# A change to a kernel

A Trainium2 kernel in raw Bass. Each change is traced through the code before it is run; then its result is given, and at the end why.

## The inputs

The reference program's inputs, by name, type and shape:

~~~text
L0_attn_x: float32 [1, 4096, 256]
L0_attn_Wq: float32 [512, 256]
L0_attn_Wk: float32 [512, 256]
L0_attn_Wv: float32 [1024, 256]
L0_attn_Wa: float32 [1024, 256]
L0_attn_ba: float32 [1024]
L0_attn_Wb: float32 [8, 256]
L0_attn_bb: float32 [8]
L0_attn_Wg: float32 [1024, 256]
L0_attn_Wo: float32 [256, 1024]
L0_attn_qc_w: float32 [512, 1, 4]
L0_attn_qc_b: float32 [512]
L0_attn_kc_w: float32 [512, 1, 4]
L0_attn_kc_b: float32 [512]
L0_attn_vc_w: float32 [1024, 1, 4]
L0_attn_vc_b: float32 [1024]
L0_attn_ln_w: float32 [128]
L0_attn_ln_b: float32 [128]
L0_ffn_gate_W: float32 [8, 256]
L0_ffn_w1_e: float32 [8, 256, 1024]
L0_ffn_w3_e: float32 [8, 256, 1024]
L0_ffn_w2_e: float32 [8, 1024, 256]
L0_ffn_w1_s: float32 [8, 256, 128]
L0_ffn_w3_s: float32 [8, 256, 128]
L0_ffn_w2_s: float32 [8, 128, 256]
~~~

## The kernel

This version passes the check below. Parts that the changes do not touch are left out, as marked.

~~~python
from contextlib import ExitStack
import numpy as np
import concourse.bass as bass
from concourse import mybir
F32 = mybir.dt.float32
F32R = mybir.dt.float32r
ALU = mybir.AluOpType
ACT = mybir.ActivationFunctionType
X = mybir.AxisListType.X
ds = bass.ds
T, D = 4096, 256
H, DK, DV, KC = 8, 64, 128, 4
PR = H // 2
P = 128
DC = D // P
TT = 256
NT = T // TT
CH, HC, SL = 8, 4, 9
M = 4
SW = M * CH
NS = TT // SW
NI = H * M
E, FF = 8, 1024
NE = E + 1
FB = FF // P
SUB = TT // P
ET = 512
ES = ET // P
TH = T // 2
HT = TH // ET
RH = TH // P
YB = 4
EPS = 1e-5
SCALE = float(DK) ** -0.5
NF = 8 + 4 + 4 + 8
CR = 2
def attention(nc, io, dram, gates_all):
    ctx = ExitStack()
    with ctx:
        def sb(name, shape):
            return ctx.enter_context(nc.sbuf_tensor(name, shape, F32))
        def sem(name):
            return ctx.enter_context(nc.semaphore(name))
# ... lines 44 to 49 left out
        ba = sb("ba", [P, H])
        bb = sb("bb", [H, 1])
        lnwb = sb("lnwb", [P, 2])
        ident, mean_w = (sb(n, [P, P]) for n in ("ident", "mean_w"))
        mean_row = sb("mean_row", [P, H, H])
        sel_v = sb("sel_v", [H, H, P])
        sel_p = sb("sel_p", [H, PR, P])
        lower = sb("lower", [P, E * E])
        eps = sb("eps", [P, 1])
        own_block = sb("own_block", [P, M])
        zero = sb("zero", [P, H])
        xT = sb("xT", [P, DC, TT])
        xt = sb("xt", [P, SUB, D])
        a = sb("a", [P, H, TT])
        bv = sb("bv", [P, H, TT])
        K = sb("K", [P, PR, TT])
        QK = sb("QK", [P, PR, 2, TT])
        oT = sb("oT", [P, H, TT])
        halo = sb("halo", [P, 16, KC - 1])
        raw = sb("raw", [P, 2, KC - 1 + TT])
        acc = sb("acc", [P, 2, TT])
        sil = sb("sil", [P, 2, TT])
        beta = sb("beta", [H, TT])
        R = sb("R", [P, NI, SL * SL])
        T0 = sb("T0", [P, 2, H, M, SL])
        TE = sb("TE", [P, 2, H, M, CH])
        D0 = sb("D0", [P, 2, H, M, SL])
        Gk = sb("Gk", [P, NI, CH * CH])
        Gq = sb("Gq", [P, NI, CH * CH])
        Wd = sb("Wd", [P, NI, 2, 16])
        Wx = sb("Wx", [P, 2, H, M, 16])
        INV = sb("INV", [P, 2, H, M, 2, 16])
        inv_tmp = sb("inv_tmp", [P, NI, 2, 3])
        Nq = sb("Nq", [P, 2, NI, 48])
        PN = sb("PN", [P, NI, 48])
        kx = sb("kx", [P, 2, PR, 2, SW])
        qkx = sb("qkx", [P, 2, PR, 2, 2, SW])
        Gx = sb("Gx", [P, 2, 2, 2, 4 * SW])
        Krow = sb("Krow", [P, 2, 2, P])
        gmask = sb("gmask", [P, 4, M, CH])
        gsm = sb("gsm", [P, 4, CH])
        P1 = sb("P1", [P, H, 4, 4])
        base = sb("base", [P, H, M - 1, CH])
        XS = sb("XS", [P, 2, H, M, CH])
        XQ = sb("XQ", [P, 2, H, M - 1, CH])
        OR = sb("OR", [P, NI, CH])
        UF = sb("UF", [P, 2, H, SW])
        uT = sb("uT", [P, 2, P])
        ddT = sb("ddT", [H, P])
        S = sb("S", [P, PR, P])
        SD = sb("SD", [P, PR, P])
        sq = acc
        rstd_rows = beta
        gt = raw
        x1 = sb("x1", [P, 2, D])
        x1T = sb("x1T", [P, 2, DC, P])
        stat = sb("stat", [P, 16])
        L = sb("L", [P, SUB, E])
        big = sb("big", [P, SUB, E, E])
        big2 = sb("big2", [P, SUB, E, E])
        small = sb("small", [P, 4, SUB])
        Lp = sb("Lp", [P, SUB, E])
        bank = [ctx.enter_context(nc.psum_tensor(f"bank{i}", [P, 512], F32)) for i in range(8)]
        xb = bank[0][:, :].rearrange("p (h x i t) -> p h x i t", h=H, x=2, i=M)
        dbc = bank[0][:, :].rearrange("p (r v) -> p r v", r=PR)
        rh = bank[1][:, 0:128].rearrange("p (h x t) -> p h x t", h=H, x=2)
        CP = bank[6][:, 0:320].rearrange("p (h t s) -> p h t s", h=H, t=CH)
        Dps = bank[6][:, 320:352].rearrange("p (h i) -> p h i", h=H)
        ut_out = bank[2][:, 0:256].rearrange("p (g v) -> p g v", g=2)
        kr_out = bank[2][:, 256:512].rearrange("p (g v) -> p g v", g=2)
        upd = [bank[i][:, 0:256].rearrange("p (r v) -> p r v", r=2) for i in (3, 4)]
        tb = bank[3][:, 0:192].rearrange("p (h i t) -> p h i t", h=H, i=M - 1)
        ge_out = bank[4][:, 0:256].rearrange("p (g c) -> p g c", g=2)
        gc_out = bank[7][:, 0:128].rearrange("p (g c) -> p g c", g=2)
        dd_out = bank[4][0:H, 384:512]
        U = bank[5][:, :].rearrange("p (b h i t) -> p b h i t", b=2, h=H, i=M)
        R9 = R[:, :, :].rearrange("p n (s r) -> p n s r", s=SL)
        RH = R[:, :, :].rearrange("p (h i) e -> p h i e", h=H)
        loaded = sem("loaded")
        ready_set = sem("ready_set")
        xT_in = sem("xT_in")
        xt_in = sem("xt_in")
        stored = [sem(f"stored{i}") for i in range(2)]
        beta_logit = sem("beta_logit")
        beta_sig = sem("beta_sig")
        projected = sem("projected")
        evacuated = sem("evacuated")
        raw_in = sem("raw_in")
        tap = sem("tap")
        halo_in = sem("halo_in")
        conv_done = sem("conv_done")
        silu_done = sem("silu_done")
        beta_bc = sem("beta_bc")
        beta_used = sem("beta_used")
        key_step = sem("key_step")
        tile_in = sem("tile_in")
        kx_in, qkx_in, gx_in, krow_in, slots_in, tabs_in, dd_in, ut_in = (sem(n) for n in (
            "kx_in", "qkx_in", "gx_in", "krow_in", "slots_in", "tabs_in", "dd_in", "ut_in"))
        gc_ps, ge_ps, kr_ps, dd_ps, dbc_ps, ut_ps, rh_ps, upd_a_ps, upd_ps, rs_ps = (sem(n) for n in (
            "gc_ps", "ge_ps", "kr_ps", "dd_ps", "dbc_ps", "ut_ps", "rh_ps", "upd_a_ps", "upd_ps", "rs_ps"))
        gsm_in, xs_in, xq_in, uf_in, sd_done, st_a, st_b, or_in = (sem(n) for n in (
            "gsm_in", "xs_in", "xq_in", "uf_in", "sd_done", "st_a", "st_b", "or_in"))
        solve, filled, out_step, gm_step = sem("solve"), sem("filled"), sem("out_step"), sem("gm_step")
        decay_step, decays_in, d0_step, d0_in, w_in, inv_step, inv_in, nq_in, xo_in, o_in, uz_in = (sem(n) for n in (
            "decay_step", "decays_in", "d0_step", "d0_in", "w_in", "inv_step", "inv_in", "nq_in", "xo_in", "o_in", "uz_in"))
        g_out, gk_in, gq_in = sem("g_out"), sem("gk_in"), sem("gq_in")
        mean_ps, centred, squared, var_ps, sd_in, normed = (sem(n) for n in (
            "mean_ps", "centred", "squared", "var_ps", "sd_root", "normed"))
        rstd_in, rstd_row_in, rstd_ps = sem("rstd_in"), sem("rstd_row_in"), sem("rstd_ps")
        gate_ps, gate_in, affine, gated = (sem(n) for n in ("gate_ps", "gate_in", "affine", "gated"))
        y_ps, resid, ln_step, ln_root, x1_in = (sem(n) for n in ("y_ps", "resid", "ln_step", "ln_root", "x1_in"))
        xT_ps, x1T_in, logit_ps = (sem(n) for n in ("xT_ps", "x1T_in", "logit_ps"))
        route_step, route_max, route_exp, routed = (sem(n) for n in ("route_step", "route_max", "route_exp", "routed"))
        block = ctx.enter_context(nc.Block())
        consts = dict(wv=wv, wa=wa, wg=wg, wo=wo, wb=wb, gw=gw, ba=ba, bb=bb, lnwb=lnwb, ident=ident, mean_w=mean_w,
                      mean_row=mean_row, sel_v=sel_v, lower=lower, eps=eps)
        n_loads = len(consts) + 4 * DC + 9 + 2 + H
        @block.sync
        def _(sp):
            for name, t in consts.items():
                sp.dma_start(t.ap(), io[name]).then_inc(loaded, 16)
            for w, name in ((wq, "wq"), (wk, "wk")):
                for c in range(DC):
                    for g in range(2):
                        sp.dma_start(w[:, c, 4 * g * DK:4 * (g + 1) * DK].rearrange("p (r d) -> p r d", r=PR),
                                     io[name][:, c].rearrange("p (r g d) -> p g r d", r=PR, g=2)[:, g]).then_inc(loaded, 16)
            for f in (0, 4):
                for g in range(2):
                    for u in range(2):
                        sp.dma_start(taps[64 * g:64 * g + 64, f + 2 * u:f + 2 * u + 2], io["taps"][64 * u:64 * u + 64, f + g:f + g + 3:2]).then_inc(loaded, 16)
            sp.dma_start(taps[:, 8:16], io["taps"][:, 8:16]).then_inc(loaded, 16)
            for g in range(2):
                sp.dma_start(own_block[64 * g:64 * g + 64], io["own_pair"]).then_inc(loaded, 16)
            sp.wait_ge(ready_set, 1)
            for h in range(H):
                sp.dma_start(sel_p[h:h + 1, h // 2, 64 * (h % 2):64 * (h % 2) + 64],
                             io["sel_p"][h:h + 1, h % PR, 64 * (h // PR):64 * (h // PR) + 64]).then_inc(loaded, 16)
            for b in range(2):
                sp.sem_inc(stored[b], 32)
            sp.sem_inc(g_out, 16 * CR)
            sp.sem_inc(gk_in, 16 * CR)
            sp.sem_inc(gq_in, 16 * CR)
            def grams(n, b):
                sp.wait_ge(gsm_in, n + 1 + CR)
                sp.dma_start(dram["gd"][b].rearrange("g x r t -> r (g x) t"), gsm[:, :, :]).then_inc(g_out, 16)
                sp.wait_ge(g_out, 16 * (n + 1 + CR))
                sp.dma_start(Gk[:, :, :].rearrange("p (g n) e -> p g (n e)", g=2),
                             dram["gd"][b, :, 0].rearrange("g r t -> g (r t)").partition_broadcast(P)).then_inc(gk_in, 16)
                sp.wait_ge(nq_in, n + CR)
                sp.dma_start(Gq[:, :, :].rearrange("p (g n) e -> p g (n e)", g=2),
                             dram["gd"][b, :, 1].rearrange("g r t -> g (r t)").partition_broadcast(P)).then_inc(gq_in, 16)
            with sp.Fori(0, NT) as tile:
                sp.wait_ge(gate_ps, tile * H + 1)
                sp.dma_start(xT[:, :, :], io["xT"][:, :, ds(tile * TT, TT)]).then_inc(xT_in, 16)
                sp.dma_start(xt[:, :, :], io["x"][:, ds(tile * SUB, SUB), :]).then_inc(xt_in, 16)
                for c in range(NS):
                    grams(tile * NS + c, c % 2)
                for q in range(SUB):
                    sp.wait_ge(x1_in, tile * SUB + q + 1)
                    sp.dma_start(dram["x1"][:, ds(tile * SUB + q, 1), :], x1[:, q % 2:q % 2 + 1, :]).then_inc(stored[q % 2], 16)
                    sp.wait_ge(x1T_in, tile * SUB + q + 1)
                    sp.dma_start(dram["x1T"][:, :, ds(tile * TT + q * P, P)], x1T[:, q % 2, :, :]).then_inc(stored[q % 2], 16)
            for b in range(2):
                sp.wait_ge(stored[b], 32 * (NT * SUB // 2 + 1))
        @block.gpsimd
        def _(pool):
            for t in (sel_p[:, :, :], kx[:, :, :, :, :], qkx[:, :, :, :, :, :], Gx[:, :, :, :, :], halo[:, :, :], S[:, :, :], INV[:, :, :, :, :, :], R[:, :, :], zero[:, :]):
                pool.memset(t, 0.0).then_inc(ready_set, 1)
            pool.wait_ge(ready_set, 9)
            pool.memset(R[:, :, 0:81:10], 1.0).then_inc(ready_set, 1)
            for b in range(2):
                pool.memset(INV[:, b].rearrange("p h i k e -> p (h i k) e")[:, :, 0:16:5], 1.0).then_inc(ready_set, 1)
            pool.wait_ge(ready_set, 12)
            tt = pool.tensor_tensor
            def decays(n, b):
                pool.wait_ge(slots_in, n + 1 + CR)
                tt(R[:, :, 2:63:20], R[:, :, 1:62:20], R[:, :, 11:72:20], ALU.mult).then_inc(decay_step, 1)
                pool.wait_ge(decay_step, n * 3 + 1)
                for o in (0, 4):
                    tt(R9[:, :, o:o + 2, o + 3:o + 5], R9[:, :, o:o + 2, o + 2:o + 3].to_broadcast([P, NI, 2, 2]),
                       R9[:, :, o + 2:o + 3, o + 3:o + 5].to_broadcast([P, NI, 2, 2]), ALU.mult).then_inc(decay_step, 1)
                pool.wait_ge(decay_step, n * 3 + 3)
                tt(R9[:, :, 0:4, 5:9], R9[:, :, 0:4, 4:5].to_broadcast([P, NI, 4, 4]),
                   R9[:, :, 4:5, 5:9].to_broadcast([P, NI, 4, 4]), ALU.mult).then_inc(decays_in, 1)
            def prefixes(n, b):
                pool.wait_ge(decays_in, n + 1 + CR)
                pool.wait_ge(tabs_in, n + 1 + CR)
                for i in range(1, M):
                    if i > 1:
                        pool.wait_ge(d0_step, n * 2 + i - 1)
                    tt(D0[:, b, :, i, :], RH[:, :, i, 0:SL], D0[:, b, :, i - 1, CH:SL].to_broadcast([P, H, SL]),
                       ALU.mult).then_inc(d0_in if i == M - 1 else d0_step, 1)
            def weights(n, b):
                pool.wait_ge(gk_in, 16 * (n + 1 + CR))
                for k in range(2):
                    g = Gk[:, :, :].rearrange("p n (j t) -> p n j t", j=CH)[:, :, 4 * k:4 * k + 3, 4 * k + 1:4 * k + 4]
                    r = R9[:, :, 4 * k + 1:4 * k + 4, 4 * k + 1:4 * k + 4]
                    w = Wd[:, :, k, :].rearrange("p n (t j) -> p n j t", t=4)[:, :, 0:3, 1:4]
                    tt(w, g, r, ALU.mult).then_inc(inv_step, 1)
                g = Gk[:, :, :].rearrange("p n (j t) -> p n j t", j=CH)[:, :, 0:4, 4:8]
                tt(Wx[:, b].rearrange("p h i (t j) -> p (h i) j t", t=4), g, R9[:, :, 1:5, 4:8], ALU.mult).then_inc(w_in, 1)
            def inverses(n, b):
                w, v, m = Wd[:, :, :, :], INV[:, b].rearrange("p h i k e -> p (h i) k e"), inv_tmp
                pool.wait_ge(inv_step, n * 7 + 2)
                tt(m[:, :, :, 0:2], w[:, :, :, 9:15:5], w[:, :, :, 4:10:5], ALU.mult).then_inc(inv_step, 1)
                pool.tensor_copy(v[:, :, :, 4:15:5], w[:, :, :, 4:15:5]).then_inc(inv_step, 1)
                pool.wait_ge(inv_step, n * 7 + 4)
                tt(v[:, :, :, 8:14:5], m[:, :, :, 0:2], w[:, :, :, 8:14:5], ALU.add).then_inc(inv_step, 1)
                pool.wait_ge(inv_step, n * 7 + 5)
                tt(m[:, :, :, 0:2], w[:, :, :, 13:15], v[:, :, :, 4:9:4], ALU.mult).then_inc(inv_step, 1)
                pool.wait_ge(inv_step, n * 7 + 6)
                tt(m[:, :, :, 2], m[:, :, :, 0], m[:, :, :, 1], ALU.add).then_inc(inv_step, 1)
                pool.wait_ge(inv_step, n * 7 + 7)
                tt(v[:, :, :, 12], m[:, :, :, 2], w[:, :, :, 12], ALU.add).then_inc(inv_in, 1)
            def query_weights(n, b):
                pool.wait_ge(gq_in, 16 * (n + 1 + CR))
                g = Gq[:, :, :].rearrange("p n (j t) -> p n j t", j=CH)
                tt(Nq[:, b, :, 0:16].rearrange("p n (t j) -> p n j t", t=4), g[:, :, 0:4, 0:4], R9[:, :, 1:5, 1:5], ALU.mult)
                tt(Nq[:, b, :, 16:48].rearrange("p n (t j) -> p n j t", t=4), g[:, :, :, 4:8], R9[:, :, 1:9, 5:9], ALU.mult).then_inc(nq_in, 1)
            def zero_next(n, b):
                pool.wait_ge(ut_ps, 4 * (n - 1 + CR))
                tt(UF[:, b], zero[:, :].unsqueeze(2).to_broadcast([P, H, SW]), zero[:, :].unsqueeze(2).to_broadcast([P, H, SW]), ALU.mult).then_inc(uz_in, 1)
            def outputs(n, c, b):
                pool.wait_ge(xs_in, n + 1 + CR)
                pool.wait_ge(xq_in, 3 * (n + 1 + CR))
                tt(XS[:, b, :, 1:M, :], XS[:, b, :, 1:M, :], XQ[:, b], ALU.add).then_inc(xo_in, 1)
                pool.wait_ge(xo_in, n + 1)
                pool.wait_ge(or_in, n + 1 + CR)
                tt(oT[:, :, c * SW:(c + 1) * SW].rearrange("p h (i t) -> p h i t", i=M), OR[:, :, :].rearrange("p (h i) t -> p h i t", h=H),
                   XS[:, b], ALU.add).then_inc(o_in, 1)
            def prepare(n, b):
                zero_next(n, b)
                decays(n, b)
                prefixes(n, b)
                weights(n, b)
                inverses(n, b)
            for x in (decays_in, d0_in, w_in, inv_in, nq_in, o_in, uz_in):
                pool.sem_inc(x, CR)
            with pool.Fori(0, NT) as tile:
                pool.wait_ge(gated, tile * H + 2)
                pool.wait_ge(y_ps, tile * SUB + 1)
                n = tile * NS
                prepare(n, 0)
                query_weights(n, 0)
                for c in range(NS):
                    n, b = tile * NS + c, c % 2
                    if c + 1 < NS:
                        prepare(n + 1, 1 - b)
                    if c:
                        outputs(n - 1, c - 1, 1 - b)
                    if c + 1 < NS:
                        query_weights(n + 1, 1 - b)
                outputs(tile * NS + NS - 1, NS - 1, (NS - 1) % 2)
        @block.scalar
        def _(act):
            def conv_part(tile, f):
                e = 8 + f
                act.wait_ge(projected, tile * NF + e + 1)
                act.wait_ge(conv_done, tile * 16 + f - 1 + 2)
                act.wait_ge(silu_done, tile * 16 + f - 1 + 2)
                act.copy(raw[:, f % 2, KC - 1:], bank[e % 2][:, 0:TT]).then_inc(raw_in, 1)
                act.activation(acc[:, f % 2, :], bank[e % 2][:, 0:TT], ACT.Identity, bias=taps[:, f, KC:KC + 1],
                               scale=taps[:, f, KC - 1:KC]).then_inc(evacuated, 1)
            def silu_part(tile, f):
                act.wait_ge(conv_done, tile * 16 + f + 1 + 2)
                if f >= 4:
                    act.wait_ge(beta_used, tile * 12 + f - 4 - 1 + 2)
                dst = QK[:, f, 1, :] if f < 4 else sil[:, f % 2, :]
                act.activation(dst, acc[:, f % 2, :], ACT.Silu).then_inc(silu_done, 1)
            def expand_keys(n, c, b):
                act.wait_ge(kr_ps, n - 1 + CR)
                for half in range(2):
                    r = slice(64 * half, 64 * half + 64)
                    i = act.copy(kx[r, b, :, half, :], K[r, :, c * SW:(c + 1) * SW])
                i.then_inc(kx_in, 1)
            def expand_queries(n, c, b):
                act.wait_ge(rs_ps, n - 1 + CR)
                for half in range(2):
                    r = slice(64 * half, 64 * half + 64)
                    i = act.copy(qkx[r, b, :, half, :, :], QK[r, :, :, c * SW:(c + 1) * SW])
                i.then_inc(qkx_in, 1)
            def slots(n, c):
                act.wait_ge(nq_in, n + CR)
                act.wait_ge(d0_in, n + CR)
                act.wait_ge(inv_in, n + CR)
                act.copy(RH[:, :, :, 1:72:10], a[:, :, c * SW:(c + 1) * SW].rearrange("p h (i t) -> p h i t", i=M)).then_inc(slots_in, 1)
            def tables(n, b):
                act.wait_ge(decays_in, n + 1 + CR)
                act.wait_ge(uf_in, 4 * (n - 1 + CR))
                act.wait_ge(xq_in, 3 * (n - 1 + CR))
                act.copy(T0[:, b], RH[:, :, :, 0:SL])
                act.copy(D0[:, b, :, 0, :], RH[:, :, 0, 0:SL])
                act.copy(TE[:, b], RH[:, :, :, 17:81:9]).then_inc(tabs_in, 1)
            def cross_grams(n, b):
                act.wait_ge(ge_ps, n + 1 + CR)
                for half in range(2):
                    r = slice(64 * half, 64 * half + 64)
                    i = act.copy(Gx[r, b, :, half, :], ge_out[r, :, :])
                i.then_inc(gx_in, 1)
            def key_rows(n, b):
                act.wait_ge(kr_ps, n + 1 + CR)
                act.copy(Krow[:, b], kr_out).then_inc(krow_in, 1)
            def decay_rows(n):
                act.wait_ge(dd_ps, n + 1 + CR)
                act.copy(ddT[:, :], dd_out).then_inc(dd_in, 1)
            def rows(n, i):
                act.wait_ge(ut_ps, n * 4 + i + 1 + 4 * CR)
                act.copy(uT[:, :, :], ut_out).then_inc(ut_in, 1)
            def first(tile):
                n = tile * NS
                expand_keys(n, 0, 0)
                expand_keys(n + 1, 1, 1)
                expand_queries(n, 0, 0)
                slots(n, 0)
                tables(n, 0)
                cross_grams(n, 0)
                key_rows(n, 0)
            def step(tile, c):
                n, b = tile * NS + c, c % 2
                rows(n, 0)
                if c + 2 < NS:
                    expand_keys(n + 2, c + 2, b)
                if c + 1 < NS:
                    expand_queries(n + 1, c + 1, 1 - b)
                decay_rows(n)
                rows(n, 1)
                if c + 1 < NS:
                    slots(n + 1, c + 1)
                    cross_grams(n + 1, 1 - b)
                rows(n, 2)
                if c + 1 < NS:
                    key_rows(n + 1, 1 - b)
                    tables(n + 1, 1 - b)
                rows(n, 3)
            act.wait_ge(loaded, 16 * n_loads)
            act.wait_ge(ready_set, 12)
            for x in (kx_in, qkx_in, gx_in, krow_in, slots_in, tabs_in, dd_in):
                act.sem_inc(x, CR)
            act.sem_inc(ut_in, 4 * CR)
            act.sem_inc(silu_done, 2)
            with act.Fori(0, NT) as tile:
                act.wait_ge(beta_logit, tile + 1)
                act.activation(beta[:, :], bank[4][0:H, 0:TT], ACT.Sigmoid, bias=bb[:, :]).then_inc(beta_sig, 1)
                for e in range(H):
                    act.wait_ge(projected, tile * NF + e + 1)
                    act.activation(a[:, e, :], bank[e % 2][:, 0:TT], ACT.Sigmoid, bias=ba[:, e:e + 1]).then_inc(evacuated, 1)
                for f in range(16):
                    conv_part(tile, f)
                    if f:
                        silu_part(tile, f - 1)
                silu_part(tile, 15)
                act.wait_ge(tile_in, tile + 1)
                act.wait_ge(silu_done, tile * 16 + 16 + 2)
                first(tile)
                for c in range(NS):
                    step(tile, c)
                for h in range(H):
                    act.wait_ge(centred, tile * H + h + 1)
                    act.wait_ge(var_ps, tile * H + h - 1 + 2)
                    act.activation(sq[:, h % 2, :], oT[:, h, :], ACT.Square).then_inc(squared, 1)
                act.wait_ge(var_ps, tile * H + H + 2)
                act.activation(rstd_rows[:, :], bank[2][0:H, 0:TT], ACT.Sqrt, bias=eps[0:H, :]).then_inc(sd_in, 1)
                for h in range(H):
                    act.wait_ge(gate_ps, tile * H + h + 1 + 1)
                    act.wait_ge(gated, tile * H + h - 1 + 2)
                    act.activation(gt[:, h % 2, 0:TT], bank[4 + h % 2][:, 0:TT], ACT.Sigmoid).then_inc(gate_in, 1)
                for q in range(SUB):
                    act.wait_ge(ln_step, (tile * SUB + q) * 4 + 2)
                    act.activation(stat[:, 10:11], stat[:, 7:8], ACT.Sqrt, bias=eps[:, :]).then_inc(ln_root, 1)
                    act.wait_ge(xT_ps, tile * SUB + q + 1 + 2)
                    act.wait_ge(stored[q % 2], 32 * (tile * (SUB // 2) + q // 2 + 1))
                    act.wait_ge(logit_ps, tile * SUB + q - 1 + 2)
                    act.copy(x1T[:, q % 2], bank[0][:, 0:D].rearrange("p (c t) -> p c t", c=DC)).then_inc(x1T_in, 1)
                act.wait_ge(route_max, tile + 1)
                act.activation(Lp[:, :, :], L[:, :, :], ACT.Exp).then_inc(route_exp, 1)
        @block.tensor
        def _(pe):
            mm, tr = pe.matmul, pe.transpose
            def project(out, w, e):
                for c in range(DC):
                    i = mm(out, w[:, c, e * P:(e + 1) * P], xT[:, c, :], start=c == 0, stop=c == DC - 1)
                return i
            def block_grams(n, c, b):
                pe.wait_ge(kx_in, n + 1 + CR)
                pe.wait_ge(gsm_in, n + CR)
                for p in range(PR):
                    i = mm(gc_out[64 * (p % 2):64 * (p % 2) + 64, p // 2, :].rearrange("p (x t) -> p x t", x=2),
                           kx[:, b, p].rearrange("p g t -> p (g t)"), QK[:, p, :, c * SW:(c + 1) * SW], start=True, stop=True)
                i.then_inc(gc_ps, 1)
            def cross_grams(n, b):
                pe.wait_ge(qkx_in, n + 1 + CR)
                pe.wait_ge(gx_in, n + CR)
                for p in range(PR):
                    i = mm(ge_out[64 * (p % 2):64 * (p % 2) + 64, p // 2, :],
                           kx[:, b, p].rearrange("p g t -> p (g t)"), qkx[:, b, p].rearrange("p g x t -> p (g x t)"), start=True, stop=True)
                i.then_inc(ge_ps, 1)
            def key_rows(n, b):
                for g in range(2):
                    i = tr(kr_out[:, g, :], kx[:, b, 2 * g:2 * g + 2].rearrange("p r g t -> p (r g t)"), ident[:, :])
                i.then_inc(kr_ps, 1)
            def decay_rows(n, b):
                pe.wait_ge(d0_in, n + 1 + CR)
                pe.wait_ge(gx_in, n + 1 + CR)
                tr(dd_out, D0[:, b, :, M - 1, CH], ident[:, :]).then_inc(dd_ps, 1)
            def decay_bc(n):
                pe.wait_ge(dd_in, n + 1 + CR)
                pe.wait_ge(xs_in, n + 1 + CR)
                for p in range(PR):
                    i = mm(dbc[:, p, :], sel_p[:, p, :], ddT[:, :], start=True, stop=True)
                i.then_inc(dbc_ps, 1)
            def state_reads(n, b):
                pe.wait_ge(qkx_in, n + 1 + CR)
                for p in (0, 2, 1, 3):
                    if p == 0:
                        pe.wait_ge(st_a, n + CR)
                    if p == 1:
                        pe.wait_ge(st_b, n + CR)
                    i = mm(bank[0][:, p * P:(p + 1) * P], S[:, p, :], qkx[:, b, p].rearrange("p g x t -> p (g x t)"), start=True, stop=True)
                i.then_inc(rs_ps, 1)
            def rows(n, i, b):
                pe.wait_ge(uf_in, n * 4 + i + 1 + 4 * CR)
                for g in range(2):
                    k = tr(ut_out[:, g, :], UF[:, b, 4 * g:4 * g + 4, :].rearrange("p h t -> p (h t)"), ident[:, :])
                k.then_inc(ut_ps, 1)
            def block_reads(n, i, b):
                pe.wait_ge(ut_in, n * 4 + i + 1 + 4 * CR)
                pe.wait_ge(xq_in, n * 3 + i + 3 * CR)
                pe.wait_ge(gx_in, n + 1 + CR)
                gx = Gx[:, b].rearrange("p g r (y t) -> p g (r y) t", t=SW)
                for g in range(2):
                    k = mm(bank[1][:, 64 * g:64 * g + 64].rearrange("p (y t) -> p y t", t=CH), uT[:, g, :],
                           gx[:, g, :, CH * (i + 1):CH * (i + 2)], start=True, stop=True)
                k.then_inc(rh_ps, 1)
            def update(n, b):
                pe.wait_ge(ut_in, n * 4 + 4 + 4 * CR)
                pe.wait_ge(krow_in, n + 1 + CR)
                for p in range(PR):
                    r = slice(64 * (p % 2), 64 * (p % 2) + 64)
                    i = mm(upd[p % 2][:, p // 2, :], Krow[r, b, p // 2, :], uT[r, p // 2, :], start=True, stop=True)
                    if p == 2:
                        i.then_inc(upd_a_ps, 1)
                i.then_inc(upd_ps, 1)
            def first(tile):
                n = tile * NS
                block_grams(n, 0, 0)
                block_grams(n + 1, 1, 1)
                cross_grams(n, 0)
                key_rows(n, 0)
                state_reads(n, 0)
            def step(tile, c):
                n, b = tile * NS + c, c % 2
                if c == 0:
                    pe.wait_ge(krow_in, n + 1 + CR)
                rows(n, 0, b)
                block_reads(n, 0, b)
                decay_rows(n, b)
                rows(n, 1, b)
                block_reads(n, 1, b)
                decay_bc(n)
                if c + 2 < NS:
                    block_grams(n + 2, c + 2, b)
                if c + 1 < NS:
                    cross_grams(n + 1, 1 - b)
                rows(n, 2, b)
                block_reads(n, 2, b)
                if c + 1 < NS:
                    key_rows(n + 1, 1 - b)
                    pe.wait_ge(krow_in, n + 2 + CR)
                rows(n, 3, b)
                update(n, b)
                if c + 1 < NS:
                    state_reads(n + 1, 1 - b)
            pe.wait_ge(loaded, 16 * n_loads)
            pe.wait_ge(ready_set, 12)
            for x in (gc_ps, ge_ps, kr_ps, dd_ps, dbc_ps, upd_a_ps, upd_ps, rs_ps):
                pe.sem_inc(x, CR)
            pe.sem_inc(ut_ps, 4 * CR)
            pe.sem_inc(rh_ps, 3 * CR)
            pe.sem_inc(gate_ps, 1)
            pe.sem_inc(y_ps, 1)
            pe.sem_inc(var_ps, 2)
            pe.sem_inc(xT_ps, 2)
            pe.sem_inc(logit_ps, 2)
            with pe.Fori(0, NT) as tile:
                pe.wait_ge(xT_in, 16 * tile + 16)
                pe.wait_ge(routed, tile + 1)
                for c in range(DC):
                    i = mm(bank[4][0:H, 0:TT], wb[:, c, :], xT[:, c, :], start=c == 0, stop=c == DC - 1)
                i.then_inc(beta_logit, 1)
                parts = [(wa, h) for h in range(H)] + [(wq, p) for p in range(PR)] + [(wk, p) for p in range(PR)]\
                    + [(wv, h) for h in range(H)]
                for e, (w, j) in enumerate(parts):
                    if e >= 2:
                        pe.wait_ge(evacuated, tile * NF + e - 1)
                    project(bank[e % 2][:, 0:TT], w, j).then_inc(projected, 1)
                    if e >= 12:
                        j = e - 12
                        if j == 0:
                            pe.wait_ge(beta_sig, tile + 1)
                        pe.wait_ge(beta_used, tile * 12 + j - 1 + 2)
                        sel = sel_p[:, j, :] if j < PR else sel_v[:, j - PR, :]
                        mm(bank[2 + j % 2][:, 0:TT], sel, beta[:, :], start=True, stop=True).then_inc(beta_bc, 1)
                pe.wait_ge(evacuated, tile * NF + NF)
                pe.wait_ge(tile_in, tile + 1)
                first(tile)
                for c in range(NS):
                    step(tile, c)
                pe.wait_ge(o_in, tile * NS + NS + CR)
                pe.wait_ge(st_b, tile * NS + NS + CR)
                def variance(h):
                    pe.wait_ge(squared, tile * H + h + 1)
                    mm(bank[2][0:H, 0:TT], mean_row[:, h, :], sq[:, h % 2, :], start=h == 0, stop=h == H - 1).then_inc(var_ps, 1)
                for h in range(H):
                    if h >= 2:
                        pe.wait_ge(centred, tile * H + h - 1)
                    mm(bank[h % 2][:, 0:TT], mean_w[:, :], oT[:, h, :], start=True, stop=True).then_inc(mean_ps, 1)
                    if h:
                        variance(h - 1)
                variance(H - 1)
                for h in range(H):
                    if h == 2:
                        for k in range(H):
                            if k == 0:
                                pe.wait_ge(rstd_row_in, tile + 1)
                            pe.wait_ge(rstd_in, tile * H + k - 1 + 2)
                            mm(bank[2 + k % 2][:, 0:TT], sel_v[:, k, :], rstd_rows[:, :], start=True, stop=True).then_inc(rstd_ps, 1)
                    if h >= 2:
                        pe.wait_ge(gate_in, tile * H + h - 1)
                    project(bank[4 + h % 2][:, 0:TT], wg, h).then_inc(gate_ps, 1)
                def transposes(q):
                    pe.wait_ge(x1_in, tile * SUB + q + 1)
                    if q:
                        pe.wait_ge(x1T_in, tile * SUB + q)
                    else:
                        pe.wait_ge(normed, tile + 1)
                    for c in range(DC):
                        i = tr(bank[0][:, c * P:(c + 1) * P], x1[:, q % 2, c * P:(c + 1) * P], ident[:, :])
                    i.then_inc(xT_ps, 1)
                def logits(q):
                    pe.wait_ge(x1T_in, tile * SUB + q + 1)
                    for c in range(DC):
                        i = mm(bank[1][:, q * E:(q + 1) * E], x1T[:, q % 2, c, :], gw[:, c, :], start=c == 0, stop=c == DC - 1)
                    i.then_inc(logit_ps, 1)
# ... lines 593 to 603 left out
        def _(dve):
# ... lines 605 to 636 left out
            def carry(n, b):
                dve.wait_ge(d0_in, n + 1 + CR)
                dve.tensor_copy(Dps, T0[:, b, :, :, CH]).then_inc(filled, 1)
                tt(tb, D0[:, b, :, 1:M, 0:CH], xb[:, :, 0, 1:M, :], ALU.mult).then_inc(filled, 1)
                dve.wait_ge(o_in, n - 1 + CR)
                tt(XS[:, b], D0[:, b, :, :, 1:SL], xb[:, :, 1, :, :], ALU.mult).then_inc(xs_in, 1)
            def bases(n, c):
                dve.wait_ge(filled, n * 3 + 2)
                tt(base[:, :, :, :], tb, bv[:, :, c * SW + CH:(c + 1) * SW].rearrange("p h (i t) -> p h i t", i=M - 1), ALU.add).then_inc(filled, 1)
            def query_reads(n, i, b):
                tt(XQ[:, b, :, i - 1, :], T0[:, b, :, i, 1:SL], rh[:, :, 1, :], ALU.mult).then_inc(xq_in, 1)
            def carry_rows(n, i, b):
                dve.wait_ge(ut_ps, n * 4 + i + 1 + 4 * CR)
                if i == 0:
                    dve.wait_ge(filled, n * 3 + 1)
                tt(UF[:, b, :, 0:CH * (i + 1)], UF[:, b, :, 0:CH * (i + 1)],
                   Dps[:, :, i + 1:i + 2].to_broadcast([P, H, CH * (i + 1)]), ALU.mult)
            def solve_block(n, c, i, b):
                at = lambda k: n * 32 + i * 8 + k
                c_all = CP[:, :, :, 4]
                if i == 0:
                    dve.wait_ge(rs_ps, n + 1 + CR)
                    dve.wait_ge(tabs_in, n + 1 + CR)
                    dve.wait_ge(inv_in, n + 1 + CR)
                    dve.wait_ge(uz_in, n + 1 + CR)
                    read, add = xb[:, :, 0, 0, :], bv[:, :, c * SW:c * SW + CH]
# ... lines 663 to 686 left out
            def decayed_state(n):
                dve.wait_ge(dbc_ps, n + 1 + CR)
                tt(SD[:, :, :], S[:, :, :], dbc, ALU.mult).then_inc(sd_done, 1)
            def next_state(n):
                dve.wait_ge(sd_done, n + 1)
                dve.wait_ge(upd_a_ps, n + 1 + CR)
                tt(S[:, 0:PR:2], SD[:, 0:PR:2], upd[0], ALU.add).then_inc(st_a, 1)
                dve.wait_ge(upd_ps, n + 1 + CR)
                tt(S[:, 1:PR:2], SD[:, 1:PR:2], upd[1], ALU.add).then_inc(st_b, 1)
            Ui = U.rearrange("p b h i t -> p b (h i) t")
            def out_low(n, b):
                dve.wait_ge(nq_in, n + 1 + CR)
                dve.wait_ge(or_in, n + CR)
                tt(PN[:, :, 0:16].rearrange("p n (t j) -> p n t j", t=4), Nq[:, b, :, 0:16].rearrange("p n (t j) -> p n t j", t=4),
                   Ui[:, b, :, 0:4].unsqueeze(2).to_broadcast([P, NI, 4, 4]), ALU.mult).then_inc(out_step, 1)
            def out_high(n, b):
                dve.wait_ge(or_in, n + CR)
                tt(PN[:, :, 16:48].rearrange("p n (t j) -> p n t j", t=4), Nq[:, b, :, 16:48].rearrange("p n (t j) -> p n t j", t=4),
                   Ui[:, b].unsqueeze(2).to_broadcast([P, NI, 4, 8]), ALU.mult).then_inc(out_step, 1)
            def out_low_sum(n):
                dve.wait_ge(out_step, n * 2 + 1)
                dve.wait_ge(o_in, n + CR)
                dve.tensor_reduce(OR[:, :, 0:4], PN[:, :, 0:16].rearrange("p n (t j) -> p n t j", t=4), X, ALU.add)
            def out_high_sum(n):
                dve.wait_ge(out_step, n * 2 + 2)
                dve.tensor_reduce(OR[:, :, 4:8], PN[:, :, 16:48].rearrange("p n (t j) -> p n t j", t=4), X, ALU.add).then_inc(or_in, 1)
            def first(tile):
                n = tile * NS
                block_grams(n)
                block_grams(n + 1)
            def step(tile, c):
                n, b = tile * NS + c, c % 2
                solve_block(n, c, 0, b)
                carry(n, b)
                carry_rows(n, 0, b)
                bases(n, c)
                solve_block(n, c, 1, b)
                query_reads(n, 1, b)
                carry_rows(n, 1, b)
                if c:
                    out_low(n - 1, 1 - b)
                solve_block(n, c, 2, b)
                query_reads(n, 2, b)
                carry_rows(n, 2, b)
                decayed_state(n)
                solve_block(n, c, 3, b)
                query_reads(n, 3, b)
                if c:
                    out_low_sum(n - 1)
                    out_high(n - 1, 1 - b)
                next_state(n)
                if c:
                    out_high_sum(n - 1)
                if c + 2 < NS:
                    block_grams(n + 2)
            def last(tile):
                n, b = tile * NS + NS - 1, (NS - 1) % 2
                out_low(n, b)
                out_high(n, b)
                out_low_sum(n)
                out_high_sum(n)
# ... lines 748 to 769 left out
                def centre(h):
                    dve.wait_ge(mean_ps, tile * H + h + 1)
                    tt(oT[:, h, :], oT[:, h, :], bank[h % 2][:, 0:TT], ALU.subtract).then_inc(centred, 1)
# ... lines 773 to 832 left out
def experts(nc, io, dram, gates_all, out):
    ctx = ExitStack()
    with ctx:
        def sb(name, shape, dtype=F32):
            return ctx.enter_context(nc.sbuf_tensor(name, shape, dtype))
        def sem(name):
            return ctx.enter_context(nc.semaphore(name))
# ... lines 840 to 853 left out
        up1 = [ctx.enter_context(nc.psum_tensor(f"up1_{i}", [P, ET], F32)) for i in range(2)]
        up3 = [ctx.enter_context(nc.psum_tensor(f"up3_{i}", [P, ET], F32)) for i in range(2)]
        dn = [ctx.enter_context(nc.psum_tensor(f"dn_{i}", [P, ET], F32)) for i in range(ES)]
# ... lines 857 to 864 left out
        def expert_loop(eng, body, first=True):
            if first:
                body(0, 0)
            with eng.Fori(0, E // 2) as pair:
                body(pair * 2 + 1, 1)
                body(pair * 2 + 2, 0)
        @block.sync
        def _(sp):
            def load_x(half):
                for c in range(DC):
                    sp.wait_ge(split[c], half * (NE + 1) + 1)
                    sp.dma_start(raw[c][:, :], dram["x1T"][:, c, half * TH:(half + 1) * TH]).then_inc(raw_in[c], 16)
            def load_w(half):
                def load(e, i):
                    for j, w in enumerate(("w1", "w3", "w2")):
                        used = half * (NE + 1) + 1 + e if j < 2 else half * NE + e
                        sp.wait_ge(split[j], used + 1)
                        sp.dma_start(raw[j][:, :], io[w][:, ds(e, 1), :, :].rearrange("p o c f -> p (o c f)")).then_inc(raw_in[j], 16)
                return load
            def load_acc(half):
                sp.dma_start(acc[:, :, :], dram["x1"][:, half * RH:(half + 1) * RH, :]).then_inc(acc_in, 16)
            def store_y(half):
                with sp.Fori(0, RH // YB) as i:
                    for b in range(YB):
                        sp.wait_ge(y_in, i * YB + (half * RH + b + 1))
                        sp.dma_start(out[:, ds(i * YB + (half * RH + b), 1), :], y[:, b:b + 1, :]).then_inc(y_out[b], 16)
            for b in range(YB):
                sp.sem_inc(y_out[b], 16)
            load_x(0)
            load_acc(0)
            expert_loop(sp, load_w(0))
            load_x(1)
            load_w(1)(0, 0)
            store_y(0)
            load_acc(1)
            expert_loop(sp, load_w(1), first=False)
            store_y(1)
            for b in range(YB):
                sp.wait_ge(y_out[b], 16 * (2 * RH // YB + 1))
        @block.gpsimd
        def _(pool):
            pool.memset(eps[:, :], EPS).then_inc(set_in, 1)
            pool.memset(gates_all[:, :, E:NE], 0.5 / E).then_inc(set_in, 1)
            pool.memset(one[:, :], 1.0).then_inc(set_in, 1)
            pool.wait_ge(set_in, 3)
            for j in range(3):
                pool.sem_inc(split[j], 1)
            with pool.Fori(0, 2) as half:
                def split_w(e, i):
                    m = half * NE + e
                    for j, w in enumerate((w1, w3, w2)):
                        loads = half * (NE + 1) + 1 + e if j < 2 else m
                        pool.wait_ge(raw_in[j], (loads + 1) * 16)
                        pool.wait_ge(down_ps, (m if isinstance(e, int) else m - 1) * (HT * FB) + 1)
                        pool.tensor_tensor(w[i][:, 0, :], raw[j][:, :], one[:, :].to_broadcast([P, DC * FF]), ALU.mult).then_inc(w_hi, 1)
                        pool.wait_ge(w_hi, m * 3 + j + 1)
                        pool.tensor_tensor(w[i][:, 1, :], raw[j][:, :], w[i][:, 0, :].bitcast(F32), ALU.subtract).then_inc(split[j], 1)
                expert_loop(pool, split_w)
        @block.tensor
        def _(pe):
            pe.sem_inc(down_ps, 1)
            with pe.Fori(0, 2) as half:
                def body(e, i):
                    with pe.Fori(0, HT) as tile:
                        n = (half * NE + e) * HT + tile
                        x_hi_t, x_lo_t = ([xs[:, part, c, ds(tile * ET, ET)] for c in range(DC)] for part in range(2))
                        def up(f):
                            pe.wait_ge(h_in, n * FB + f - 1 + 2)
                            for w, ps, done in ((w1[i], up1[f % 2], gate_ps), (w3[i], up3[f % 2], up_ps)):
                                for c in range(DC):
                                    cols = slice(c * FF + f * P, c * FF + f * P + P)
                                    pe.matmul(ps[:, :], w[:, 0, cols], x_hi_t[c], start=c == 0, stop=False)
                                    pe.matmul(ps[:, :], w[:, 0, cols], x_lo_t[c], start=False, stop=False)
                                    k = pe.matmul(ps[:, :], w[:, 1, cols], x_hi_t[c], start=False, stop=c == DC - 1)
                                k.then_inc(done, 1)
                        def down(f):
                            pe.wait_ge(lo_in, n * FB + f + 1 + 2)
                            for q in range(ES):
                                if f == 0:
                                    pe.wait_ge(added, n * ES + q + 1)
                                tok, cols = slice(q * P, (q + 1) * P), slice(f * D, (f + 1) * D)
                                h_hi, h_lo = hs[:, f % 3, 0, tok], hs[:, f % 3, 1, tok]
                                pe.matmul(dn[q][:, 0:D], h_hi, w2[i][:, 0, cols], start=f == 0, stop=False)
                                pe.matmul(dn[q][:, 0:D], h_hi, w2[i][:, 1, cols], start=False, stop=False)
                                k = pe.matmul(dn[q][:, 0:D], h_lo, w2[i][:, 0, cols], start=False, stop=f == FB - 1)
                            k.then_inc(down_ps, 1)
                        pe.wait_ge(split[0], half * (NE + 1) + e + 3)
                        pe.wait_ge(split[1], half * (NE + 1) + e + 3)
                        pe.wait_ge(split[2], half * NE + e + 2)
                        for f in range(FB):
                            up(f)
                            if f >= 2:
                                down(f - 2)
                        down(FB - 2)
                        down(FB - 1)
                expert_loop(pe, body)
        @block.scalar
        def _(act):
            act.wait_ge(set_in, 3)
            def split_x(half):
                for c in range(DC):
                    act.wait_ge(raw_in[c], (half * (NE + 1) + 1) * 16)
                    act.wait_ge(down_ps, half * (NE * HT * FB) + 1)
                    act.copy(xs[:, 0, c, :], raw[c][:, :]).then_inc(x_hi, 1)
            split_x(0)
            for half in range(2):
                def body(e, i):
                    with act.Fori(0, HT) as tile:
                        n = ((half * NE + e) * HT + tile) * FB
                        for f in range(FB):
                            act.wait_ge(gate_ps, n + f + 1)
                            act.wait_ge(lo_in, n + f - 1 + 2)
                            act.activation(g[:, f % 2, :], up1[f % 2][:, :], ACT.Silu).then_inc(gate_in, 1)
                            act.wait_ge(h_in, n + f + 1 + 2)
                            act.wait_ge(down_ps, n + (f - 2 if f >= 3 else 0) + 1)
                            act.copy(hs[:, f % 3, 0, :], g[:, f % 2, :]).then_inc(hi_in, 1)
                expert_loop(act, body)
                if half == 0:
                    split_x(1)
                act.wait_ge(ln_step, (half + 1) * 2 * RH + half * 2)
                act.activation(sd[:, :], mean_var[:, :, 1], ACT.Sqrt, bias=eps[:, :]).then_inc(root, 1)
        @block.vector
        def _(dve):
            dve.sem_inc(h_in, 2)
            dve.sem_inc(lo_in, 2)
            dve.sem_inc(added, ES)
            dve.wait_ge(set_in, 3)
            def split_x(half):
                for c in range(DC):
                    dve.wait_ge(x_hi, half * DC + c + 1)
                    dve.tensor_tensor(xs[:, 1, c, :], raw[c][:, :], xs[:, 0, c, :].bitcast(F32), ALU.subtract).then_inc(split[c], 1)
            split_x(0)
            for half in range(2):
                def body(e, i):
                    with dve.Fori(0, HT) as tile:
                        m = (half * NE + e) * HT + tile
                        for f in range(FB):
                            dve.wait_ge(up_ps, m * FB + f + 1)
                            dve.wait_ge(gate_in, m * FB + f + 1)
                            dve.tensor_tensor(g[:, f % 2, :], g[:, f % 2, :], up3[f % 2][:, :], ALU.mult).then_inc(h_in, 1)
                            dve.wait_ge(hi_in, m * FB + f + 1)
                            dve.tensor_tensor(hs[:, f % 3, 1, :], g[:, f % 2, :], hs[:, f % 3, 0, :].bitcast(F32), ALU.subtract).then_inc(lo_in, 1)
                        dve.wait_ge(acc_in, half * 16 + 16)
                        dve.wait_ge(down_ps, m * FB + FB + 1)
                        for q in range(ES):
                            dve.wait_ge(added, m * ES + q + 1)
                            r = ds(tile * ES + q, 1)
                            dve.scalar_tensor_tensor(acc[:, r, :].rearrange("p o d -> p (o d)"), dn[q][:, 0:D],
                                                     gates_all[:, ds(half * RH + tile * ES + q, 1), ds(e, 1)].rearrange("p o d -> p (o d)"),
                                                     acc[:, r, :].rearrange("p o d -> p (o d)"), ALU.mult, ALU.add).then_inc(added, 1)
                expert_loop(dve, body)
                if half == 0:
                    split_x(1)
                with dve.Fori(0, RH // 2) as i:
                    for b in range(2):
                        row = acc[:, ds(i * 2 + b, 1), :].rearrange("p o d -> p (o d)")
                        dve.wait_ge(added, (half * NE + NE) * (HT * ES) + ES)
                        dve.bn_stats(stats[:, b, 0:6], row)
                        dve.drain()
                        dve.bn_aggr(stats[:, b, 6:8], stats[:, b, 0:6]).then_inc(ln_step, 1)
                        dve.wait_ge(ln_step, half * (2 * RH + 2) + (i * 2 + b) * 2 + 1)
                        dve.tensor_copy(mean_var[:, ds(i * 2 + b, 1), :].rearrange("p o d -> p (o d)"), stats[:, b, 6:8]).then_inc(ln_step, 1)
                k = (half + 1) * 2 * RH + half * 2
                dve.wait_ge(root, half + 1)
                dve.reciprocal(rstd[:, :], sd[:, :]).then_inc(ln_step, 1)
                dve.wait_ge(ln_step, k + 1)
                dve.scalar_tensor_tensor(shift[:, :], mean_var[:, :, 0], -1.0, rstd[:, :], ALU.mult, ALU.mult).then_inc(ln_step, 1)
                dve.drain()
                with dve.Fori(0, RH // YB) as i:
                    for b in range(YB):
                        dve.wait_ge(y_out[b], half * (16 * RH // YB) + 16 * i + 16)
                        dve.tensor_scalar(y[:, b, :], acc[:, ds(i * YB + b, 1), :].rearrange("p o d -> p (o d)"),
                                          rstd[:, ds(i * YB + b, 1)], shift[:, ds(i * YB + b, 1)], ALU.mult, ALU.add).then_inc(y_in, 1)
def build(nc, io, dram, out):
    dram = dict(dram, gd=nc.dram_tensor("gram_d", (2, 2, 2, P, CH), F32, kind="Internal").ap())
    gates = nc.alloc_sbuf_tensor("gates", [P, T // P, NE], F32)
    attention(nc, io, dram, gates)
    experts(nc, io, dram, gates, out)
def kernel(**inputs):
# ... lines 1044 to 1046 left out
    v = {k.split("_", 2)[2] if not k.startswith("L0_ffn") else k[len("L0_ffn_"):]: _np.asarray(x)
         for k, x in inputs.items()}
    def rows(m):
        return m.reshape(-1, P, m.shape[1]).transpose(1, 0, 2)
    perm = _np.concatenate([_np.arange(h * DK, h * DK + DK) for p in range(PR) for h in (p, p + PR)])
# ... lines 1052 to 1062 left out
    arrays = dict(
        xT=rows(x.T), x=x.reshape(-1, P, D).transpose(1, 0, 2),
        wq=rows(v["Wq"].T[:, perm]), wk=rows(v["Wk"].T[:, perm]), wv=rows(v["Wv"].T), wa=rows(v["Wa"].T),
        wg=rows(v["Wg"].T), wo=rows(v["Wo"].T), wb=rows(v["Wb"].T), gw=rows(v["gate_W"].T),
        taps=conv.reshape(16, P, KC + 1).transpose(1, 0, 2), ba=v["ba"].reshape(H, P).T, bb=v["bb"][:, None],
        lnwb=_np.stack([v["ln_w"], v["ln_b"]], 1),
        ident=_np.eye(P, dtype=_np.float32), own_pair=_np.tile(_np.repeat(_np.eye(PR, dtype=_np.float32), CH, 0), (2, 1)), half_ones=half_ones,
# ... lines 1070 to 1080 left out
    for name, arr in arrays.items():
        arr = _np.ascontiguousarray(arr)
        feeds["in_" + name] = arr
        io[name] = nc.dram_tensor("in_" + name, arr.shape, mybir.dt.from_np(arr.dtype), kind="ExternalInput").ap()
    io["const_loads"] = [n for n in arrays if n not in ("x", "xT", "w1", "w3", "w2")]
    out = nc.dram_tensor("out0", (P, T // P, D), F32, kind="ExternalOutput").ap()
    dram = dict(x1=nc.dram_tensor("x1_d", (P, T // P, D), F32, kind="Internal").ap(),
                x1T=nc.dram_tensor("x1T_d", (P, DC, T), F32, kind="Internal").ap())
# ... lines 1089 to 1092 left out
~~~

## The check

Each version is built for the chip and then run in the instruction-level simulator with its race detector on. The run must end, and the outputs must be finite and agree with the reference within bounds. A version can fail by a data race, a semaphore race, a deadlock, NaN or inf, wrong values, a read of memory that it has not written, or a refusal by the build. The simulator fills memory that was never written with NaN and refuses most reads of bytes that still belong to an earlier tile. The race detector takes semaphore waits and drains, with what follows from them, as order. Queue order serves between TensorE's matmuls and transposes, except in the row-tile case below; on another engine it does not order a compute instruction's write after an earlier compute instruction's read, whatever the distance. It also counts as data races, when nothing orders them, two engines on one PSUM bank and 32-partition quadrant, reads included; two matmuls from different row tiles of one tiling mode into one bank and quadrant; and two Pool instructions in which different Q7 cores both read or both write the same 16 partitions, the cores being counted from each operand's start partition. A wait on an engine's compute instruction covers its earlier compute instructions. Most reads of SBUF or PSUM bytes last written under another tensor's name are refused, padding included.

## Change 1, to the kernel above

~~~diff
--- before.py
+++ after.py
@@ -280,9 +280,9 @@
             def prepare(n, b):
                 zero_next(n, b)
                 decays(n, b)
-                prefixes(n, b)
                 weights(n, b)
                 inverses(n, b)
+                prefixes(n, b)
             for x in (decays_in, d0_in, w_in, inv_in, nq_in, o_in, uz_in):
                 pool.sem_inc(x, CR)
             with pool.Fori(0, NT) as tile:
@@ -290,15 +290,13 @@
                 pool.wait_ge(y_ps, tile * SUB + 1)
                 n = tile * NS
                 prepare(n, 0)
-                query_weights(n, 0)
                 for c in range(NS):
                     n, b = tile * NS + c, c % 2
+                    query_weights(n, b)
                     if c + 1 < NS:
                         prepare(n + 1, 1 - b)
                     if c:
                         outputs(n - 1, c - 1, 1 - b)
-                    if c + 1 < NS:
-                        query_weights(n + 1, 1 - b)
                 outputs(tile * NS + NS - 1, NS - 1, (NS - 1) % 2)
         @block.scalar
         def _(act):
@@ -331,7 +329,6 @@
             def slots(n, c):
                 act.wait_ge(nq_in, n + CR)
                 act.wait_ge(d0_in, n + CR)
-                act.wait_ge(inv_in, n + CR)
                 act.copy(RH[:, :, :, 1:72:10], a[:, :, c * SW:(c + 1) * SW].rearrange("p h (i t) -> p h i t", i=M)).then_inc(slots_in, 1)
             def tables(n, b):
                 act.wait_ge(decays_in, n + 1 + CR)
@@ -367,19 +364,19 @@
             def step(tile, c):
                 n, b = tile * NS + c, c % 2
                 rows(n, 0)
+                if c + 1 < NS:
+                    expand_queries(n + 1, c + 1, 1 - b)
+                    slots(n + 1, c + 1)
+                decay_rows(n)
+                rows(n, 1)
                 if c + 2 < NS:
                     expand_keys(n + 2, c + 2, b)
                 if c + 1 < NS:
-                    expand_queries(n + 1, c + 1, 1 - b)
-                decay_rows(n)
-                rows(n, 1)
-                if c + 1 < NS:
-                    slots(n + 1, c + 1)
+                    tables(n + 1, 1 - b)
                     cross_grams(n + 1, 1 - b)
                 rows(n, 2)
                 if c + 1 < NS:
                     key_rows(n + 1, 1 - b)
-                    tables(n + 1, 1 - b)
                 rows(n, 3)
             act.wait_ge(loaded, 16 * n_loads)
             act.wait_ge(ready_set, 12)
~~~

### Trace

1. The diff, hunk by hunk.
   - `prepare`: `prefixes` moves behind `weights` and `inverses` (D0, d0_in, d0_step, tabs_in; Wd, Wx, INV, w_in, inv_step, inv_in).
   - Pool loop: `query_weights` moves to the head of each trip (Nq, Gq, R, nq_in).
   - `slots`: the wait on inv_in goes (R diagonal, slots_in).
   - ACT `step`: `expand_queries` and `slots` follow `rows(n, 0)`. `expand_keys` and `tables` follow `rows(n, 1)`.

2. Does the Pool loop run a new sequence? Old: prep0, qw0, prep1, qw1, prep2, out0, qw2, and at the end prep7, out5, qw7, out6, out7. New trips: c=0 gives qw0, prep1; c=1 gives qw1, prep2, out0; c=2 gives qw2, prep3, out1; c=6 gives qw6, prep7, out5; c=7 gives qw7, out6, then out7. The sequences are identical, so only the order inside `prepare` changes.

3. The dropped inv_in wait protected Wd and inv_tmp. `weights(n+1)` writes Wd, which `inverses(n)` reads, and Pool order alone does not order that write. `slots(n+1)` still waits `d0_in >= n+1+CR`, which is reached by the last multiply of `prefixes(n)`. That now stands after `inverses(n)`, so the wait covers it. slots_in then releases `decays(n+1)`, ahead of `weights(n+1)`. For n=0, d0_in must be 3: two from the start, one from prefixes(0). The order stands.

4. R is single. Before `slots(n+1)` writes the diagonal, its readers are decays(n), weights(n), prefixes(n), query_weights(n) and ACT `tables(n)`. nq_in and d0_in cover the Pool ones. `prefixes(n)` waits `tabs_in >= n+1+CR`, so d0_in also carries the three table copies. No reader is left loose by the earlier slot write.

5. `inverses(n+1)` and `weights(n+1)` no longer stand behind tabs_in. Could they overwrite INV or Wx of buffer 1-b while DVE solves n-1? `zero_next(n+1)` waits `ut_ps >= 4*(n+CR)`. Moreover `slots(n+1)` follows `rows(n, 0)`, hence ut_ps of (n,0), hence uf_in of (n,0), which DVE raises in step n after every instruction of step n-1. slots_in carries that to `decays(n+1)`. The hidden tail of `solve_block` therefore does not matter. For a tile's n=0, Pool first waits on `gated` from the previous tile.

6. `tables(n+1)` now runs before `rows(n, 2)`. Its T0, TE and D0 row 0 were last read for n-1. It waits `uf_in >= 4*(n+CR)` and `xq_in >= 3*(n+CR)`, both the final counts of n-1. Prefixes(n-1) is covered by decays_in of n+1. PE `decay_rows(n-1)` reads D0; ACT took dd_ps of n-1 before this step's slots, so the prefix writes of n+1 follow it.

7. Gk: the Gk load of n+1 needs weights(n) finished, and the printed sync code waits only on gsm_in, g_out and an older nq_in. `block_grams` of DVE is left out, so its guard is unseen. A direct wait on w_in, inv_in or d0_in would each still cover weights(n), since prefixes now comes later.

8. Deadlock, middle trip n=3. ACT stops in slots(4) for query_weights(3), which follows outputs(1) on Pool. That needs or_in of 1, raised in DVE step 2, already over once rows(3,0) passed. It also needs the Gq load of 3, which needs gsm of 3 (end of DVE step 1) and nq_in of 2. Prefixes(3) needs tables(3), run in ACT step 2. Nothing waits on decay_rows(3), which comes later on ACT.
   - tables(4) needs decays(4), which needs slots(4), already issued, and ut_ps of 2.
   - PE block_grams(5) waits for the later expand_keys(5), which needs only kr_ps of key_rows(3), from PE step 2. PE has served rows(3,1) before stopping there.
   - cross_grams(4) has its qkx copy early.
   - Trip 0: slots(1) needs query_weights(0). weights(0) needs slots(0) and gsm of 0; neither needs tables. Trip 7 skips the calls guarded by `c + 1 < NS` or `c + 2 < NS`.

9. Bank 4 holds ge_out, dd_out and upd[1]. `decay_bc(n)` waits dd_in before PE writes ge_out for n+1. `update(n)` waits the fourth ut_in, after ACT's cross_grams. The Trainium skill's PSUM page asks for guarding by bank and quadrant; these waits give it.

10. `expand_keys` and `expand_queries` keep kr_ps and rs_ps waits for the buffer two back, so their swap exposes no kx or qkx reader. The inv_step count stays seven per n (two, then five), and d0_step two per n; the moved prefixes touches neither inv_step nor w_in. Operands and shapes are unchanged.

11. Weighing: no fault found. The riskiest new access is the Pool write of Wd and INV before the tabs_in wait, closed by `act.wait_ge(d0_in, n + CR)` with the `rows(n, 0)` ahead of `slots`. The unseen Gk guard leaves a small doubt. The forecast is a pass.

Verdict before the run: it passes the check (chance of passing: 86 in 100).

### Result

The version failed with a data race.

~~~text
RaceCondition: Single-core race (core 0)
READ(R) without proper synchronization with prior op WRITE(R) which is Pool instruction #22, but this READ is only synchronized with Pool instructions through #21.
Prior Instruction I-286 :  PL TensorTensor wait:S[decay_step]>=R[Pool_tmp_283] out=[dt.float32@R_set+5:[[2592, 128], [81, 32], [9, 4], [1, 4]]] in=[dt.float32@R_set+4:[[2592, 128], [81, 32], [9, 4], [0, 4]], dt.float32@R_set+41:[[2592, 128], [81, 32], [0, 4], [1, 4]]] op=AluOpType.mult  update:S[decays_in]++1
Current Instruction I-292 :  PL TensorTensor out=[dt.float32@Wx_set:[[1024, 128], [16, 32], [1, 4], [4, 4]]] in=[dt.float32@Gk_set+4:[[2048, 128], [64, 32], [8, 4], [1, 4]], dt.float32@R_set+13:[[2592, 128], [81, 32], [9, 4], [1, 4]]] op=AluOpType.mult  update:S[w_in]++1
~~~

## Trying a fix

The write is the last multiply of `decays`, I-286, Pool instruction #22: rows 0 to 3, columns 5 to 8 of R's 9-by-9 blocks (offset 5). The read is the Wx multiply of `weights`, I-292: rows 1 to 4, columns 4 to 7 (offset 13). They share rows 1 to 3, columns 5 to 7. The wait `decay_step` at `n * 3 + 3` covers only the earlier multiplies, hence #21; #22 raises `decays_in`. Pool waited for that only in `prefixes`, formerly ahead of `weights`. Moving `prefixes` behind `inverses` took the wait away, and queue order does not replace it. A repair can wait on `decays_in` before the Wx multiply. Heading `weights` with it keeps the new order; `query_weights` still follows the wait in `prefixes`.

~~~diff
--- before.py
+++ after.py
@@ -241,4 +241,5 @@
                        ALU.mult).then_inc(d0_in if i == M - 1 else d0_step, 1)
             def weights(n, b):
+                pool.wait_ge(decays_in, n + 1 + CR)
                 pool.wait_ge(gk_in, 16 * (n + 1 + CR))
                 for k in range(2):
~~~

With CR increments at the start and one per `decays`, `n + 1 + CR` is reached only when the last multiply of the same n has finished, so the Wx read is ordered. The instruction waited for is already issued on Pool, so no cycle of waits arises and no count changes. `slots` still gets `inverses` through `d0_in`. The left-out guard of Gk in DVE's `block_grams` remains a small doubt; a pass is likely. Chance of passing: 88 in 100.

The patched version passed the check.

The pass confirms the missing `decays_in` wait as the fault, and the patch cures it; the patched version was not run on a chip. At the head of `weights` the wait also holds the two Wd products, which `pool.wait_ge(decay_step, n * 3 + 3)` already covers. Directly before the Wx product would be narrower. What that costs was not timed. The rest of change 1 stays, and the doubt over the left-out Gk guard raised no error.

## Why change 1 failed

The rule that decides is the check's: semaphore waits and drains count as order, and queue order serves between TensorE's matmuls and transposes, except in the row-tile case, not between Pool's compute instructions. Before the change, the first line of `prefixes` also protected the Wx product of `weights` behind it; `inverses` reads no R.

Harm on a chip is unclear. Both operands start at partition 0, so each core reads what it wrote itself, while the Trainium skill's GPSIMD page warns of stale reads across different cores.

The trace in hindsight. Step 4 is true as far as it goes, but it stopped short. It began "R is single" and then listed only the readers that must finish before the next `slots`. It did not ask whether the writers of R finish before `weights` reads it. Step 3 followed Wd through `weights` and closed with "The order stands". Step 5 noticed that `weights` and `inverses` "no longer stand behind tabs_in", but tested only overwriting of INV and Wx, and passed over the other wait that moved with the same block.

Listing both waits at the head of `prefixes`, and asking of each which later Pool read relied on it, would have shown the gap from printed lines alone. Step 11 instead named the early writes of Wd and INV as the riskiest access.

Step 8 also said that nothing waits on `decay_rows(3)`. PE `decay_bc` waits `dd_in` for it; what holds is that the printed chain to `slots(4)` does not need it.

To carry over. When a Pool block moves behind others, list the waits that move with it and, for each block left in front, check that every read of a recent Pool write still has a wait or a drain that covers that write. Check the writer-to-reader order as well as the reuse of the buffer.
